# A change to a kernel

A Trainium2 kernel in raw Bass. Each change is traced through the code before it is run; then its result is given, and at the end why.

## The inputs

From the reference program:

~~~python
kernel_name = 'mk_audio_tower_d1_tok_audfeat768_r4_5dee88'
~~~

The reference program's inputs, by name, type and shape:

~~~text
x: float32 [64, 90, 250]
L0_tok_W: float32 [192, 1440]
L0_tok_b: float32 [192]
L0_attn_W_qkv: float32 [192, 576]
L0_attn_b_qkv: float32 [576]
L0_ffn_norm_scale: float32 [192]
L0_ffn_gate_w: float32 [16, 192]
L0_ffn_gate_b: float32 [16]
L0_ffn_mlp1_w: float32 [16, 768, 192]
L0_ffn_mlp1_b: float32 [16, 768]
L0_ffn_mlp2_w: float32 [16, 192, 384]
L0_ffn_mlp2_b: float32 [16, 192]
~~~

## The kernel

This version passes the check below. Parts that the changes do not touch are left out, as marked.

~~~python
from contextlib import ExitStack
import concourse.bass as bass
from concourse import mybir
F32 = mybir.dt.float32
F16 = mybir.dt.float16
I32 = mybir.dt.int32
U32 = mybir.dt.uint32
ALU = mybir.AluOpType
ACT = mybir.ActivationFunctionType
AX = mybir.AxisListType
CLIPS, CHANNELS, PATCH, SEQ = 64, 90, 16, 15
TOKENS = CLIPS * SEQ
TILES = 8
TT = TOKENS // TILES
FEAT = CHANNELS * PATCH
FC = 12
FK = FEAT // FC
GK = 128
GC = FEAT // GK
GR = FEAT - GC * GK
STRIPS = GK // GR
H = 192
HC = 2
HK = H // HC
E, K, I = 16, 4, 384
IC = I // 128
W1E = HC * 2 * I
W2E = IC * H
SLOTS = 128
SLOT_BITS = 7
MT = TOKENS * K // SLOTS + E - 1
PAIRS = TILES * K
AHEAD = 2
EPS = 1e-5
LIMIT, ALPHA = 7.0, 1.702
SCALE = 1.0 / float(H) ** 0.5
OFF_CLIP = -1.0e30
KA = 128
KB = H - KA
ROW = H + KB + E
BIAS = 2 * I + I
STAGE = BIAS + 2 * IC
WE = STAGE + IC * H
RING = 5
FIRST = (0, 2, 6, GC)
EARLY = TILES - 2
XG = 6
YS = 6
GETS = 5
STAGES = 3
SKIP = 4096.0
REST = 4
POOL_EVERY = 3
def audio_tower_kernel(nc, x, tok_w, tok_b, qkv_w, qk_b, v_b, norm_scale, gate_w, gate_b,
                       w1, b1, w2, b2, out):
    ctx = ExitStack()
    with ctx:
        def sb(name, shape, dt=F32):
            return ctx.enter_context(nc.sbuf_tensor(name, shape, dt))
        def sem(name):
            return ctx.enter_context(nc.semaphore(name))
        t_rows = nc.dram_tensor("t_rows", (TOKENS, ROW), F32).ap()
        w_sb = sb("w_sb", [128, E * WE])
        tokw = sb("tokw", [128, (GC + STRIPS) * H])
        tokw_sb = tokw[:, 0:GC * H].rearrange("p (c n) -> p c n", c=GC)
        tokw_rem = tokw[:, GC * H:(GC + STRIPS) * H].rearrange("p (c n) -> p c n", c=STRIPS)
        qkvw = sb("qkvw", [128, HC * (3 * H + 2)])
        qkvw_sb = qkvw[0:HK, :].rearrange("p (c n) -> p c n", c=HC)
        gatew_sb = sb("gatew_sb", [HK, HC, E])
        b2_sb = sb("b2_sb", [E, H])
        b1_sb = sb("b1_sb", [E, 2 * I])
        tokb_sb = sb("tokb_sb", [TT, H])
        vb_sb = sb("vb_sb", [TT, H])
        qkb_sb = sb("qkb_sb", [HK, 4])
        nscale_sb = sb("nscale_sb", [TT, H])
        gateb_sb = sb("gateb_sb", [TT, E])
        ident = sb("ident", [128, 128])
        clip_mask = sb("clip_mask", [TT, TT])
        before = sb("before", [TT, SLOTS], F16)
        ones = sb("ones", [TT, SLOTS], F16)
        iota_e = sb("iota_e", [TT, E])
        iota_s = sb("iota_s", [TT, SLOTS], F16)
        token_id = sb("token_id", [TT, TILES])
        lower = sb("lower", [E, TILES, E], F16)
        minus_half = sb("minus_half", [TT, 2])
        var_mult = sb("var_mult", [TT, 2])
        var_add = sb("var_add", [TT, 2])
        uc = sb("uc", [TT, 2, H])
        x_sb = sb("x_sb", [GK, RING * GC * TT])
        xrem_sb = sb("xrem_sb", [GK, TILES // STRIPS, TT])
        h = sb("h", [TT, TILES, H])
        hn_all = sb("hn_all", [128, TILES * H])
        hn = hn_all[0:TT, :].rearrange("p (i n) -> p i n", i=TILES)
        ln2_all = sb("ln2_all", [128, TILES * H])
        ln2 = ln2_all[0:TT, :].rearrange("p (i n) -> p i n", i=TILES)
        bn = sb("bn", [TT, TILES, 6])
        mv = sb("mv", [TT, TILES, 2])
        mv2 = sb("mv2", [TT, TILES, 2])
        var_eps = sb("var_eps", [TT, TILES])
        rstd = sb("rstd", [TT, TILES])
        var2 = sb("var2", [TT, TILES, 2])
        rstd2 = sb("rstd2", [TT, TILES, 2])
        hT = sb("hT", [HK, 2, HC, TT])
        tT = sb("tT", [HK, 2, HC, TT])
        key_all = sb("key_all", [128, 2 * HC * TT])
        key = key_all[0:HK, :].rearrange("p (b m t) -> p b m t", b=2, m=HC)
        fold = sb("fold", [HK, HC, H])
        fold_k = sb("fold_k", [HK, HC])
        fold_q = qkvw_sb[:, :, 3 * H + 1]
        fold_1 = sb("fold_1", [TT, 1])
        int_sb = key_all[:, 0:3 * 160].bitcast(I32).rearrange("p (a n) -> p a n", a=3)
        v = sb("v", [TT, 2, H + 1])
        sm = sb("sm", [TT, TT])
        nmax = sb("nmax", [TT, TILES])
        prob = sb("prob", [TT, TT])
        psums = sb("psums", [TT, TILES])
        rsum = sb("rsum", [TT, TILES])
        probT = sb("probT", [TT, TT])
        logits = sb("logits", [TT, TILES, E])
        top = sb("top", [TT, TILES, 8])
        topi = sb("topi", [TT, TILES, 8], U32)
        topif = sb("topif", [TT, TILES, K])
        nh = TILES * K * E
        hot = tokw[0:TT, 0:nh].rearrange("p (i k e) -> p i k e", i=TILES, k=K)
        prod = tokw[0:TT, nh:2 * nh].rearrange("p (i k e) -> p i k e", i=TILES, k=K)
        hot3 = tokw[0:TT, 0:nh].rearrange("p (c e) -> p c e", e=E)
        prod3 = tokw[0:TT, nh:2 * nh].rearrange("p (c e) -> p c e", e=E)
        mask = sb("mask", [TT, TILES, E], F16)
        dv = sb("dv", [TT, TILES, K])
        ev = sb("ev", [TT, TILES, K])
        es = sb("es", [TT, TILES])
        route = sb("route", [TT, TILES, K])
        comb = sb("comb", [TT, TILES, E])
        comb_prod = qkvw[0:TT, 0:K * TILES * E].rearrange("p (k i e) -> p k i e", k=K, i=TILES)
        combT = sb("combT", [E, TILES, TT])
        cnt_i = tokw[0:E, 2 * nh:2 * nh + 2 * TT].bitcast(I32).rearrange("p (a t) -> p a t", a=2)
        cnt_t = sb("cnt_t", [E, TT], F16)
        cnt_c = sb("cnt_c", [E, 1])
        upto = sb("upto", [E, E], F16)
        iota_c = sb("iota_c", [E, MT])
        ended = sb("ended", [E, MT], F16)
        o = K * TILES * E
        pos_i = qkvw[0:TT, o:o + 3 * PAIRS].bitcast(I32).rearrange("p (a c) -> p a c", a=3)
        pos_lo = qkvw[0:TT, o + 3 * PAIRS:o + 4 * PAIRS]
        pos_hi = qkvw[0:TT, o + 4 * PAIRS:o + 5 * PAIRS].bitcast(F16)[:, 0:PAIRS]
        owner = sb("owner", [1, 2 * MT + 6], I32)
        counts = sb("counts", [E, 2], F16)
        pad_now = sb("pad_now", [SLOTS, MT])
        get_row = sb("get_row", [SLOTS, MT], U32)
        put_row = sb("put_row", [SLOTS, MT], U32)
        xg_all = sb("xg_all", [SLOTS, XG * ROW])
        xg = [xg_all[:, c * ROW:(c + 1) * ROW] for c in range(XG)]
        ysb = [ln2_all[:, c * H:(c + 1) * H] for c in range(YS)]
        x_ring = x_sb[:, :].rearrange("p (r c t) -> p r c t", r=RING, c=GC)
        nl = PAIRS * SLOTS
        nr = PAIRS * MT
        o = STAGES * STAGE
        stage = [x_sb[:, c * STAGE:(c + 1) * STAGE] for c in range(STAGES)]
        lo = x_sb[:, o:o + nl // 2]
        lo_hot = x_sb[0:TT, o:o + nl // 2].bitcast(F16).rearrange("p (c s) -> p c s", c=PAIRS)
        glu = [lo[:, c * I:(c + 1) * I] for c in (0, 1)]
        gs = [lo[:, (2 + c) * I:(3 + c) * I] for c in (0, 1)]
        lin = lo[:, 4 * I:5 * I]
        o += nl // 2
        xT = [x_sb[:, o + c * 2 * SLOTS:o + (c + 1) * 2 * SLOTS].rearrange("p (c t) -> p c t", c=2) for c in (0, 1)]
        o = 2 * nh + 2 * TT
        hi = tokw[:, o:o + nr]
        hi_val = tokw[0:TT, o:o + nr].bitcast(F16).rearrange("p (c v m) -> p c v m", c=PAIRS, v=2)
        act_a = [hi[:, c * I:(c + 1) * I] for c in (0, 1)]
        bank = [ctx.enter_context(nc.psum_tensor(f"bank{n}", [128, 512], F32)) for n in range(8)]
        ps_emb = [bank[int(i == 1)][0:TT, 0:H] for i in range(TILES)]
        ps_bias = bank[7][:, 0:2 * IC * E].rearrange("p (q e) -> p q e", e=E)
        ps_hT = bank[2][0:HK, 0:HC * TT].rearrange("p (c t) -> p c t", c=HC)
        o = HC * (H + 1)
        ps_fold = bank[3][0:HK, 0:o].rearrange("p (c n) -> p c n", c=HC)
        ps_fold_k = bank[3][0:HK, o:o + HC]
        ps_fold_1 = bank[3][0:TT, o + HC:o + HC + 1]
        ps_key = bank[3][0:HK, 0:HC * TT].rearrange("p (c t) -> p c t", c=HC)
        ps_v = bank[4][0:TT, 0:H + 1]
        ps_s = bank[5][0:TT, 0:TT]
        ps_pT = bank[6][0:TT, 0:TT]
        ps_o = bank[7][0:TT, 0:H]
        late = [bank[int(i < TILES - 1)] for i in range(TILES)]
        ps_tT = [late[i][0:HK, 0:HC * TT].rearrange("p (c t) -> p c t", c=HC) for i in range(TILES)]
        ps_gate = [late[i][0:TT, HC * TT:HC * TT + E] for i in range(TILES)]
        ps_end = bank[7][0:E, 0:1]
        ps_owner = bank[7][0:1, 1:1 + MT]
        ps_first = bank[7][0:1, 1 + MT:1 + 2 * MT]
        ps_rank = bank[4][0:TT, 0:TILES * E]
        ps_cnt = bank[5][0:E, 0:TT]
        ps_rows = bank[6][0:SLOTS, 0:2 * MT]
        ps_cT = [bank[n][0:E, 0:4 * TT].rearrange("p (c t) -> p c t", c=4) for n in (0, 1)]
        ps_b2 = [bank[n][0:TT, 0:2 * H].rearrange("p (c t) -> p c t", c=2) for n in (3, 2, 4, 5)]
        ps_glu = [bank[n][:, 0:I] for n in (0, 1)]
        ps_lin = [bank[n][:, 0:I] for n in (7, 2)]
        ps_xT = bank[6][:, 0:2 * SLOTS].rearrange("p (c t) -> p c t", c=2)
        ps_y = [bank[n][:, 0:H] for n in (3, 4)]
        s_x = [sem(f"s_x{c}") for c in range(TILES)]
        s_xrem = sem("s_xrem")
        s_wrem = sem("s_wrem")
        s_first = [sem(f"s_first{n}") for n in range(len(FIRST) - 1)]
        s_small = sem("s_small")
        s_qkvw = sem("s_qkvw")
        s_w = sem("s_w")
        s_b1 = sem("s_b1")
        s_bias = sem("s_bias")
        s_biasc = sem("s_biasc")
        N_W = 2 * E + 2 * (E // REST)
        N_SMALL = 6
        s_tokb = sem("s_tokb")
        s_pool = sem("s_pool")
        s_const = sem("s_const")
        s_iotas = sem("s_iotas")
        s_emb = sem("s_emb")
        s_h = sem("s_h")
        s_stat = sem("s_stat")
        s_rstd = sem("s_rstd")
        s_hn = sem("s_hn")
        s_hT = sem("s_hT")
        s_hTc = sem("s_hTc")
# ... lines 221 to 259 left out
        s_b2 = sem("s_b2")
        s_b2c = sem("s_b2c")
        s_cntc = sem("s_cntc")
        s_one = sem("s_one")
# ... lines 264 to 275 left out
        s_base = sem("s_base")
        s_got = [sem(f"s_got{c}") for c in range(XG)]
        s_put = [sem(f"s_put{c}") for c in range(YS)]
        s_base_out = sem("s_base_out")
        s_landed = sem("s_landed")
        s_xT = sem("s_xT")
        s_xTc = sem("s_xTc")
        s_stage = sem("s_stage")
        s_up = sem("s_up")
        s_glu = sem("s_glu")
        s_silu = sem("s_silu")
        s_lin = sem("s_lin")
        s_a = sem("s_a")
        s_y = sem("s_y")
        s_yc = sem("s_yc")
        EXPERTS_EACH = 4
        def expert_numbers(engine, j):
            n = min(EXPERTS_EACH, MT - j)
            return nc.values_load_multi_w_load_instructions(owner[0:1, j:j + n], engines=[engine],
                                                            min_val=0, max_val=E - 1)[1]
        x_rows = x.rearrange("i p c t -> i (p c) t")
        x_main = x_rows[:, 0:GC * GK, :].rearrange("i (q c) t -> i q c t", c=GC)
        x_rest = x_rows[:, GC * GK:FEAT, :]
        tok_rows = tok_w.rearrange("p c n -> (p c) n")
        tok_main = tok_rows[0:GC * GK, :].rearrange("(q c) n -> q c n", c=GC)
        tok_rest = tok_rows[GC * GK:FEAT, :]
        w_blocks = w_sb[:, :].rearrange("p (e n) -> p e n", e=E)
        out_rows = out[0:TOKENS, :]
        block = ctx.enter_context(nc.Block())
        @block.sync
        def _(sp):
            for n in range(len(FIRST) - 1):
                c = slice(FIRST[n], FIRST[n + 1])
                sp.dma_start(x_ring[:, 0, c], x_main[0][:, c, :]).then_inc(s_first[n], 16)
            each = TILES // STRIPS
            for n in range(STRIPS):
                sp.dma_start(xrem_sb[n * GR:(n + 1) * GR, :, :],
                             x_rest[n * each:(n + 1) * each].rearrange("i q t -> q i t")).then_inc(s_xrem, 16)
            def load_tile(i):
                if i >= RING:
                    sp.wait_ge(s_emb, i - RING + 1)
                sp.dma_start(x_ring[:, i % RING], x_main[i]).then_inc(s_x[i], 16)
            def load_experts(e0):
                for part in range(2):
                    src = w1[e0:e0 + REST, KA // HC:HK, :].rearrange("e k (c q n) -> (k c) e q n", c=HC, q=2)
                    sp.dma_start(w_blocks[part * KB:(part + 1) * KB, e0:e0 + REST, 2 * I:BIAS],
                                 src[:, :, part, :]).then_inc(s_w, 16)
                for e in range(e0, e0 + REST):
                    sp.dma_start(w_blocks[:, e, 0:2 * I],
                                 w1[e, 0:KA // HC, :].rearrange("k (c n) -> (k c) n", c=HC)).then_inc(s_w, 16)
                    sp.dma_start(w_blocks[:, e, STAGE:WE], w2[e]).then_inc(s_w, 16)
            for i in range(1, RING):
                load_tile(i)
            for i in range(RING, TILES):
                load_experts(REST * (i - RING))
                load_tile(i)
            for e in range(REST * (TILES - RING), E, REST):
                load_experts(e)
            for i in range(TILES):
                sp.wait_ge(s_t, i + 1)
                rows = t_rows[i * TT:(i + 1) * TT, :]
                sp.dma_start(rows[:, 0:H], hn[:, i, :]).then_inc(s_trow, 16)
                sp.dma_start(rows[:, H:H + KB], hn[:, i, KA:H]).then_inc(s_trow, 16)
            sp.wait_ge(s_comb, 1)
            sp.dma_start(t_rows.rearrange("(i p) n -> p i n", p=TT)[:, :, H + KB:ROW],
                         comb[:, :, :]).then_inc(s_trow, 16)
            sp.wait_ge(s_b2c, 4)
            sp.dma_start(out_rows.rearrange("(i p) n -> p i n", p=TT), h[:, :, :]).then_inc(s_base_out, 16)
            sp.wait_ge(s_base_out, 16)
            sp.sem_inc(s_landed, 1)
            for j in range(MT):
                sp.wait_ge(s_put[j % YS], 16 * (j // YS + 1))
                sp.sem_inc(s_landed, 1)
        @block.gpsimd
        def _(pool):
            n = 0
            def link(ins):
                nonlocal n
                n += 1
                ins.then_inc(s_pool, 1)
                pool.wait_ge(s_pool, n)
# ... lines 357 to 373 left out
            g.affine_select(out=before[:, :], in_=before[:, :], compare_op=ALU.is_ge, fill=0.0, base=-1,
                            pattern=[[1, SLOTS]], channel_multiplier=-1).then_inc(s_const, 1)
            link(g.memset(lower[:, :, :], float(SLOTS)))
            g.affine_select(out=lower[:, :, :], in_=lower[:, :, :], compare_op=ALU.is_ge, fill=0.0, base=-1,
                            pattern=[[0, TILES], [1, E]], channel_multiplier=-1).then_inc(s_const, 1)
# ... lines 379 to 384 left out
            def root(i):
                pool.wait_ge(s_stat, i + 1)
                g.tensor_tensor(rstd[:, i:i + 1], var_eps[:, i:i + 1], minus_half[:, 0:1], ALU.pow).then_inc(s_rstd, 1)
            def v_bias(i):
                pool.wait_ge(s_hn, i + 1)
                g.tensor_tensor(h[:, i, :], h[:, i, :], vb_sb[:, :], ALU.add).then_inc(s_vb, 1)
            def root2(i):
                pool.wait_ge(s_var2, i + 1)
                g.tensor_tensor(rstd2[:, i, :], var2[:, i, :], minus_half[:, :], ALU.pow).then_inc(s_rms, 1)
            def add_norm2(i):
                pool.wait_ge(s_rms, i + 1)
                link(g.tensor_scalar(ln2[:, i, :], h[:, i, :], mv2[:, i, 0:1], rstd2[:, i, 0:1],
                                     ALU.subtract, ALU.mult))
                pool.wait_ge(s_u, i + 1)
                g.tensor_tensor(h[:, i, :], h[:, i, :], ln2[:, i, :], ALU.add).then_inc(s_base, 1)
# ... lines 400 to 422 left out
            pool.wait_ge(s_pos, 1)
            for c in range(POOL_EVERY - 1, PAIRS, POOL_EVERY):
                g.tensor_scalar(lo_hot[:, c, :], iota_s[:, :], pos_lo[:, c:c + 1], None,
                                ALU.is_equal).then_inc(s_hot_pool, 1)
            def gather(m):
                g.indirect_dma_start(out=xg[m % XG], out_offset=None, in_=t_rows,
                                     in_offset=bass.IndirectOffsetOnAxis(ap=get_row[:, m:m + 1], axis=0),
                                     ).then_inc(s_got[m % XG], 16)
            def scatter(m):
                after = pool.value_load(owner[0:1, MT + m:MT + m + 1], min_val=1, max_val=MT + 1)
                pool.wait_ge(s_yc, m + 1)
                pool.wait_ge(s_landed, after)
                g.indirect_dma_start(out=out_rows,
                                     out_offset=bass.IndirectOffsetOnAxis(ap=put_row[:, m:m + 1], axis=0),
                                     in_=ysb[m % YS], in_offset=None, compute_op=ALU.add,
                                     bounds_check=TOKENS - 1, oob_is_err=False,
                                     ).then_inc(s_put[m % YS], 16)
            pool.wait_ge(s_table, 1)
            pool.wait_ge(s_trow, 16 * (2 * TILES + 1))
            for m in range(GETS):
                gather(m)
            pool.wait_ge(s_table, 2)
            pool.wait_ge(s_owner, 2)
            for j in range(MT):
                if j + GETS < MT:
                    if j > 0:
                        pool.wait_ge(s_xT, j)
                        pool.wait_ge(s_yc, j)
                    gather(j + GETS)
                if j > 0:
                    scatter(j - 1)
            scatter(MT - 1)
        @block.scalar
        def _(act):
# ... lines 457 to 470 left out
            act.dma_start(b2_sb[:, :], b2).then_inc(s_small, 16)
            act.dma_start(b1_sb[:, :], b1[0]).then_inc(s_b1, 16)
            def copy_hT(i):
                act.wait_ge(s_hT, i + 1)
                if i >= 2:
                    act.wait_ge(s_v, i - 1)
                    act.wait_ge(s_s, i - 1)
                a.copy(hT[:, i % 2], ps_hT).then_inc(s_hTc, 1)
            def softmax(i):
                act.wait_ge(s_nmax, i + 1)
                if i >= 1:
                    act.wait_ge(s_pT, i)
                a.activation(prob[:, :], sm[:, :], ACT.Exp, bias=nmax[:, i:i + 1],
                             accum_out=psums[:, i:i + 1]).then_inc(s_prob, 1)
            def copy_pT(i):
                act.wait_ge(s_pT, i + 1)
                if i >= 1:
                    act.wait_ge(s_o, i)
                a.copy(probT[:, :], ps_pT).then_inc(s_pTc, 1)
            def copy_v(i):
                act.wait_ge(s_v, i + 1)
                if i >= 2:
                    act.wait_ge(s_o, i - 1)
                a.copy(v[:, i % 2, :], ps_v).then_inc(s_vc, 1)
            def copy_tT(i):
                act.wait_ge(s_tT, i + 1)
                if i >= 2:
                    act.wait_ge(s_gate, i - 1)
                a.copy(tT[:, i % 2], ps_tT[i]).then_inc(s_tTc, 1)
            act.wait_ge(s_fold, 1)
            a.copy(fold[:, :, :], ps_fold[:, :, 0:H]).then_inc(s_foldc, 1)
            a.activation(fold_k[:, :], ps_fold_k, ACT.Copy, scale=SCALE).then_inc(s_foldc, 1)
            a.activation(fold_q, ps_fold[:, :, H], ACT.Copy, scale=SCALE).then_inc(s_foldc, 1)
            a.activation(fold_1[:, :], ps_fold_1, ACT.Copy, scale=SCALE).then_inc(s_foldc, 1)
            copy_hT(0)
            for i in range(TILES + 3):
# ... lines 507 to 517 left out
            for n in range(2):
                act.wait_ge(s_cT, n + 1)
                a.activation(combT[:, 4 * n:4 * n + 4, :], ps_cT[n], ACT.Copy, scale=ALPHA).then_inc(s_cTc, 1)
            act.wait_ge(s_hi, 1)
            for i in range(TILES):
                c = slice(K * i, K * i + K)
                a.activation(hi_val[:, c, 0, :], hi_val[:, c, 1, :], ACT.Copy,
                             scale=token_id[:, i:i + 1]).then_inc(s_hi_val, 1)
            a.activation(fold_1[:, :], fold_1[:, :], ACT.Silu)
            act.wait_ge(s_owner, 2)
            act.wait_ge(s_biasc, 1)
            act.wait_ge(s_w, 16 * N_W)
            number = {}
            def stage_up(j):
                if j % EXPERTS_EACH == 0:
                    for n, e in enumerate(expert_numbers(a.engine, j)):
                        number[j + n] = e
                if j >= STAGES:
                    act.wait_ge(s_lin, j - STAGES + 1)
                a.copy(stage[j % STAGES], w_sb[:, bass.ds(number[j] * WE, STAGE)]).then_inc(s_stage, 1)
            def silu(j):
                act.wait_ge(s_glu, j + 1)
                if j >= 2:
                    act.wait_ge(s_a, j - 1)
                a.activation(gs[j % 2], glu[j % 2], ACT.Silu, scale=ALPHA).then_inc(s_silu, 1)
            def copy_y(j):
                act.wait_ge(s_y, j + 1)
                if j >= YS:
                    act.wait_ge(s_landed, j - YS + 2)
                a.activation(ysb[j % YS], ps_y[j % 2], ACT.Copy,
                             scale=xg[j % XG][:, bass.ds(number[j] + H + KB, 1)]).then_inc(s_yc, 1)
            for j in range(STAGES - 1):
                stage_up(j)
            for j in range(MT):
                if j + STAGES - 1 < MT:
                    stage_up(j + STAGES - 1)
                silu(j)
                if j > 0:
                    copy_y(j - 1)
            copy_y(MT - 1)
        @block.vector
        def _(dve):
            d = nc.vector
            n = 0
            def link(ins):
                nonlocal n
                n += 1
                ins.then_inc(s_dve, 1)
                dve.wait_ge(s_dve, n)
            d.memset(tokw_rem[:, :, :], 0.0).then_inc(s_one, 1)
            d.memset(counts[:, 0:1], 1.0)
            dve.wait_ge(s_iotas, 2)
            d.tensor_copy(iota_e[:, :], int_sb[0:TT, 0, 0:E])
            d.tensor_copy(iota_s[:, :], int_sb[0:TT, 0, 0:SLOTS])
            d.tensor_copy(token_id[:, :], int_sb[0:TT, 1, 0:TILES])
            d.tensor_copy(iota_c[:, :], int_sb[0:E, 0, 0:MT])
            dve.wait_ge(s_tokb, 16)
            def embed(i):
                dve.wait_ge(s_emb, i + 1)
                d.tensor_tensor(h[:, i, :], ps_emb[i], tokb_sb[:, :], ALU.add).then_inc(s_h, 1)
                dve.wait_ge(s_h, i + 1)
                link(d.bn_stats(bn[:, i, :], h[:, i, :]))
                link(d.bn_aggr(mv[:, i, :], bn[:, i, :]))
                d.tensor_scalar(var_eps[:, i:i + 1], mv[:, i, 1:2], EPS, None, ALU.add).then_inc(s_stat, 1)
            def normalise(i):
                dve.wait_ge(s_rstd, i + 1)
                d.tensor_scalar(hn[:, i, :], h[:, i, :], mv[:, i, 0:1], rstd[:, i:i + 1],
                                ALU.subtract, ALU.mult).then_inc(s_hn, 1)
            def scores(i):
                dve.wait_ge(s_s, i + 1)
                dve.wait_ge(s_vc, i + 1)
                if i >= 1:
                    dve.wait_ge(s_prob, i)
                d.scalar_tensor_tensor(out=sm[:, :], in0=ps_s, scalar=v[:, i % 2, H:H + 1], in1=clip_mask[:, :],
                                       op0=ALU.add, op1=ALU.add).then_inc(s_sm, 1)
                if i >= 1:
                    d.reciprocal(rsum[:, i - 1:i], psums[:, i - 1:i]).then_inc(s_rsum, 1)
                dve.wait_ge(s_sm, i + 1)
                d.tensor_reduce(nmax[:, i:i + 1], sm[:, :], AX.X, ALU.max, negate=True).then_inc(s_nmax, 1)
            def copy_key(i):
                dve.wait_ge(s_key, i + 1)
                if i >= 2:
                    dve.wait_ge(s_s, i - 1)
                d.scalar_tensor_tensor(out=key[:, i % 2], in0=ps_key, scalar=SCALE,
                                       in1=fold_k[:, :].unsqueeze(2).to_broadcast([HK, HC, TT]),
                                       op0=ALU.mult, op1=ALU.add).then_inc(s_keyc, 1)
            def add_gate_bias(j):
                dve.wait_ge(s_gate, j + 1)
                dve.wait_ge(s_rms, j + 1)
                d.scalar_tensor_tensor(out=logits[:, j, :], in0=ps_gate[j], scalar=rstd2[:, j, 1:2],
                                       in1=gateb_sb[:, :], op0=ALU.mult, op1=ALU.add).then_inc(s_logit, 1)
            def largest(j):
                dve.wait_ge(s_logit, j + 1)
                d.max(top[:, j, :], logits[:, j, :]).then_inc(s_top, 1)
            def their_experts(j):
                dve.wait_ge(s_top, j + 1)
                d.max_index(topi[:, j, :], top[:, j, :], logits[:, j, :]).then_inc(s_topi, 1)
# ... lines 615 to 638 left out
            def normalise2(i):
                dve.wait_ge(s_rms, i + 1)
                dve.wait_ge(s_u, i + 1)
                d.tensor_scalar(hn[:, i, :].rearrange("p (k c) -> p c k", c=HC),
                                uc[:, i % 2, :].rearrange("p (c k) -> p c k", c=HC),
                                rstd2[:, i, 1:2], None, ALU.mult).then_inc(s_t, 1)
# ... lines 645 to 647 left out
            def hots(lo, hi):
                c = slice(K * lo, K * hi)
                link(d.tensor_copy(topif[:, lo:hi, :], topi[:, lo:hi, 0:K]))
                link(d.tensor_tensor(hot3[:, c], topif[:, lo:hi, :].rearrange("p i k -> p (i k)").unsqueeze(2)
                                     .to_broadcast([TT, K * (hi - lo), E]),
                                     iota_e[:, :].unsqueeze(1).to_broadcast([TT, K * (hi - lo), E]), ALU.is_equal))
                with nc.allow_low_precision("counts of 0 and 1 are exact"):
                    d.tensor_reduce(mask[:, lo:hi, :], hot[:, lo:hi, :, :].rearrange("p i k e -> p i e k"), AX.X,
                                    ALU.add).then_inc(s_mask, 1)
# ... lines 657 to 661 left out
            dve.wait_ge(s_bias, 1)
            biases = w_blocks[:, :, BIAS:STAGE].rearrange("p e q -> p q e")
            d.tensor_copy(biases[:, 0:IC, :], ps_bias[:, 0:IC, :])
            d.tensor_scalar(biases[:, IC:2 * IC, :], ps_bias[:, IC:2 * IC, :], 1.0, None, ALU.add).then_inc(s_biasc, 1)
            for i in range(TILES + 2):
                if 1 <= i <= TILES:
# ... lines 668 to 701 left out
            dve.wait_ge(s_cnt, 1)
            link(d.tensor_scalar(cnt_i[:, 0, :], ps_cnt, float(SLOTS - 1), None, ALU.add))
            link(d.tensor_scalar(cnt_i[:, 1, :], cnt_i[:, 0, :], SLOT_BITS, None, ALU.arith_shift_right))
            d.tensor_copy(cnt_t[:, :], cnt_i[:, 1, :]).then_inc(s_cntc, 1)
# ... lines 706 to 709 left out
            with nc.allow_low_precision("whole numbers"):
                link(d.tensor_reduce(pos_i[:, 0, :], prod3, AX.X, ALU.add))
            d.tensor_scalar(pos_i[:, 1, :], pos_i[:, 0, :], SLOTS - 1, None, ALU.bitwise_and)
            link(d.tensor_scalar(pos_i[:, 2, :], pos_i[:, 0, :], SLOT_BITS, None, ALU.arith_shift_right))
            d.tensor_copy(pos_lo, pos_i[:, 1, :]).then_inc(s_pos, 1)
            link(d.tensor_copy(pos_hi, pos_i[:, 2, :]))
            d.tensor_tensor(hi_val[:, :, 1, :], pos_hi.unsqueeze(2).to_broadcast([TT, PAIRS, MT]),
                            iota_s[:, 0:MT].unsqueeze(1).to_broadcast([TT, PAIRS, MT]),
                            ALU.is_equal).then_inc(s_hi, 1)
            dve.wait_ge(s_end, 1)
            link(d.tensor_copy(cnt_c[:, :], ps_end))
            d.tensor_scalar(ended[:, :], iota_c[:, :], cnt_c[:, 0:1], None, ALU.is_ge).then_inc(s_ended, 1)
            for c in [c for c in range(PAIRS) if c % POOL_EVERY < POOL_EVERY - 1]:
                d.tensor_scalar(lo_hot[:, c, :], iota_s[:, :], pos_lo[:, c:c + 1], None,
                                ALU.is_equal).then_inc(s_hot, 1)
            dve.wait_ge(s_own, 1)
            d.tensor_scalar(owner[:, 0:MT], ps_owner, float(E - 1), None, ALU.min).then_inc(s_owner, 1)
            d.tensor_scalar(owner[:, MT:2 * MT], ps_first, 1.0, None, ALU.add).then_inc(s_owner, 1)
            dve.wait_ge(s_rows, 1)
            d.tensor_copy(get_row[:, :], ps_rows[:, 0:MT]).then_inc(s_table, 1)
            link(d.tensor_scalar(pad_now[:, :], ps_rows[:, MT:2 * MT], -SKIP, SKIP, ALU.mult, ALU.add))
            d.tensor_tensor(put_row[:, :], pad_now[:, :], ps_rows[:, 0:MT], ALU.add).then_inc(s_table, 1)
            dve.wait_ge(s_base, TILES)
            for q in range(4):
                dve.wait_ge(s_b2, q + 1)
                d.tensor_tensor(h[:, 2 * q:2 * q + 2, :], h[:, 2 * q:2 * q + 2, :], ps_b2[q],
                                ALU.add).then_inc(s_b2c, 1)
            def copy_xT(j):
                dve.wait_ge(s_xT, j + 1)
                d.tensor_copy(xT[j % 2], ps_xT).then_inc(s_xTc, 1)
            def clip(j):
                bias = stage[j % STAGES][:, BIAS:STAGE]
                dve.wait_ge(s_up, j + 1)
                for m in range(IC):
                    c = slice(m * SLOTS, (m + 1) * SLOTS)
                    ins = d.tensor_scalar(glu[j % 2][:, c], ps_glu[j % 2][:, c], bias[:, m:m + 1], LIMIT,
                                          ALU.add, ALU.min)
                ins.then_inc(s_glu, 1)
                if j > 0:
                    dve.wait_ge(s_a, j)
                for m in range(IC):
                    c = slice(m * SLOTS, (m + 1) * SLOTS)
                    ins = d.tensor_scalar(lin[:, c], ps_lin[j % 2][:, c], bias[:, IC + m:IC + m + 1], LIMIT + 1.0,
                                          ALU.add, ALU.min)
                ins.then_inc(s_lin, 1)
            def gated(j):
                dve.wait_ge(s_silu, j + 1)
                dve.wait_ge(s_lin, j + 1)
                if j >= 2:
                    dve.wait_ge(s_y, j - 1)
                d.scalar_tensor_tensor(out=act_a[j % 2], in0=lin, scalar=1.0 - LIMIT, in1=gs[j % 2],
                                       op0=ALU.max, op1=ALU.mult).then_inc(s_a, 1)
            copy_xT(0)
            copy_xT(1)
            for j in range(MT):
                clip(j)
                if j + 2 < MT:
                    copy_xT(j + 2)
                gated(j)
        @block.tensor
        def _(pe):
            t = nc.tensor
            def turn_h(i):
                pe.wait_ge(s_hn, i + 1)
                if i >= 1:
                    pe.wait_ge(s_hTc, i)
                for c in range(HC):
                    ins = t.transpose(ps_hT[:, c, :], hn[:, i, c * HK:(c + 1) * HK], ident[0:TT, 0:TT])
                ins.then_inc(s_hT, 1)
            def embed(i):
                if i >= 1:
                    pe.wait_ge(s_x[i], 16)
                if i >= 2:
                    pe.wait_ge(s_h, i if i > 2 else 1)
                for c in range(GC):
                    if i == 0 and c in FIRST:
                        pe.wait_ge(s_first[FIRST.index(c)], 32)
                    t.matmul(ps_emb[i], x_ring[:, i % RING, c, :], tokw_sb[:, c, :], start=(c == 0), stop=False)
                if i == 0:
                    pe.wait_ge(s_xrem, 16 * STRIPS)
                    pe.wait_ge(s_wrem, 16 * STRIPS)
                t.matmul(ps_emb[i], xrem_sb[:, i % (TILES // STRIPS), :], tokw_rem[:, i // (TILES // STRIPS), :],
                         start=False, stop=True).then_inc(s_emb, 1)
            def fold_weights():
                def product(dst, lhs, rhs):
                    for c in range(HC):
                        ins = t.matmul(dst, lhs(c), rhs(c), start=(c == 0), stop=(c == HC - 1))
                    return ins
# ... lines 798 to 804 left out
                pe.wait_ge(s_b1, 16)
                for q in range(2 * IC):
                    ins = t.transpose(ps_bias[:, q, :], b1_sb[:, q * 128:(q + 1) * 128], ident[0:E, 0:E])
                ins.then_inc(s_bias, 1)
            def keys(i):
                pe.wait_ge(s_hTc, i + 1)
                if i == 0:
                    pe.wait_ge(s_foldc, 4)
                if i >= 1:
                    pe.wait_ge(s_keyc, i)
                for m in range(HC):
                    for c in range(HC):
                        ins = t.matmul(ps_key[:, m, :], fold[:, c, m * HK:(m + 1) * HK], hT[:, i % 2, c, :],
                                       start=(c == 0), stop=(c == HC - 1))
                ins.then_inc(s_key, 1)
            def value(i):
                if i >= 1:
                    pe.wait_ge(s_vc, i)
                for c in range(HC):
                    ins = t.matmul(ps_v, hT[:, i % 2, c, :], qkvw_sb[:, c, 2 * H + 1:3 * H + 2],
                                   start=(c == 0), stop=(c == HC - 1))
                ins.then_inc(s_v, 1)
            def score(i):
                pe.wait_ge(s_keyc, i + 1)
                if i >= 1:
                    pe.wait_ge(s_sm, i)
                for c in range(HC):
                    ins = t.matmul(ps_s, key[:, i % 2, c, :], hT[:, i % 2, c, :],
                                   start=(c == 0), stop=(c == HC - 1))
                ins.then_inc(s_s, 1)
            def turn_p(i):
                pe.wait_ge(s_prob, i + 1)
                if i >= 1:
                    pe.wait_ge(s_pTc, i)
                t.transpose(ps_pT, prob[:, :], ident[0:TT, 0:TT]).then_inc(s_pT, 1)
            def context(i):
                pe.wait_ge(s_pTc, i + 1)
                pe.wait_ge(s_vc, i + 1)
                if i >= 1:
                    pe.wait_ge(s_h2, i)
                else:
                    pe.wait_ge(s_biasc, 1)
                t.matmul(ps_o, probT[:, :], v[:, i % 2, 0:H], start=True, stop=True).then_inc(s_o, 1)
            def turn_t(i):
                pe.wait_ge(s_u, i + 1)
                if 1 <= i < TILES - 1:
                    pe.wait_ge(s_logit, i)
                if i == TILES - 1:
                    pe.wait_ge(s_h, TILES)
                for c in range(HC):
                    ins = t.transpose(ps_tT[i][:, c, :], uc[:, i % 2, c * HK:(c + 1) * HK], ident[0:TT, 0:TT])
                ins.then_inc(s_tT, 1)
            def gate(i):
                pe.wait_ge(s_tTc, i + 1)
                for c in range(HC):
                    ins = t.matmul(ps_gate[i], tT[:, i % 2, c, :], gatew_sb[:, c, :],
                                   start=(c == 0), stop=(c == HC - 1))
                ins.then_inc(s_gate, 1)
            def count(lo, hi):
                for i in range(lo, hi):
                    ins = t.matmul(ps_cnt, mask[:, i, :], ones[:, 0:TT], start=(i == 0), stop=(i == TILES - 1))
                return ins
# ... lines 867 to 899 left out
            m2 = mask[:, :, :].rearrange("p i e -> p (i e)")
            t.matmul(ps_rank, before[:, 0:TT], m2, start=True, stop=False)
            for s in range(1, TILES):
                t.matmul(ps_rank[:, s * E:TILES * E], ones[:, 0:TT], m2[:, 0:(TILES - s) * E],
                         start=False, stop=False)
            pe.wait_ge(s_cntc, 1)
            t.matmul(ps_rank, cnt_t[:, :], lower[:, :, :].rearrange("p i e -> p (i e)"),
                     start=False, stop=True).then_inc(s_rank, 1)
            t.matmul(ps_end, upto[:, :], cnt_t[:, 0:1], start=True, stop=True).then_inc(s_end, 1)
            pe.wait_ge(s_comb, 1)
            pe.wait_ge(s_logit, TILES)
# ... lines 911 to 914 left out
            def bias2(q):
                pe.wait_ge(s_cTc, q // 2 + 1)
                for i in range(2):
                    ins = t.matmul(ps_b2[q][:, i, :], combT[:, 2 * q + i, :], b2_sb[:, :],
                                   start=True, stop=True)
                ins.then_inc(s_b2, 1)
            bias2(0)
            pe.wait_ge(s_ended, 1)
            t.matmul(ps_owner, counts[:, 0:1], ended[:, :], start=True, stop=True)
            t.matmul(ps_first, counts[:, 1:2], ended[:, :], start=True, stop=True).then_inc(s_own, 1)
            for c in range(PAIRS):
                if c % K == 0:
                    by_pool = (c + K) // POOL_EVERY
                    pe.wait_ge(s_hot, c + K - by_pool)
                    pe.wait_ge(s_hot_pool, by_pool)
                    pe.wait_ge(s_hi_val, c // K + 1)
                ins = t.matmul(ps_rows, lo_hot[:, c, :], hi_val[:, c, :, :],
                               start=(c == 0), stop=(c == PAIRS - 1))
            ins.then_inc(s_rows, 1)
            pe.wait_ge(s_pos, 1)
            for q in range(1, 4):
                bias2(q)
            def turn_x(j):
                pe.wait_ge(s_got[j % XG], 16 * (j // XG + 1))
                if j == 0:
                    pe.wait_ge(s_table, 2)
                else:
                    pe.wait_ge(s_xTc, j)
                for c in range(2):
                    ins = t.transpose(ps_xT[:, c, :], xg[j % XG][:, c * KA:(c + 1) * KA], ident[:, :])
                ins.then_inc(s_xT, 1)
            def up(j):
                pe.wait_ge(s_stage, j + 1)
                pe.wait_ge(s_xTc, j + 1)
                if j < 2:
                    pe.wait_ge(s_b2c, 2)
                w = stage[j % STAGES]
                x_t = xT[j % 2]
                outs = (ps_glu[j % 2], ps_lin[j % 2])
                for p in range(2):
                    for m in range(IC):
                        t.matmul(outs[p][:, m * SLOTS:(m + 1) * SLOTS], w[:, p * I + m * 128:p * I + (m + 1) * 128],
                                 x_t[:, 0, :], start=(m == 0), stop=False, skip_group_check=True)
                for m in range(IC):
                    for p in range(2):
                        r = slice(p * KB, (p + 1) * KB)
                        ins = t.matmul(outs[p][:, m * SLOTS:(m + 1) * SLOTS],
                                       w[r, 2 * I + m * 128:2 * I + (m + 1) * 128], x_t[r, 1, :],
                                       start=False, stop=True, skip_group_check=True)
                ins.then_inc(s_up, 1)
            number = {}
            def down(j):
                if j % EXPERTS_EACH == 0:
                    for n, e in enumerate(expert_numbers(t.engine, j)):
                        number[j + n] = e
                pe.wait_ge(s_a, j + 1)
                if j >= 2:
                    pe.wait_ge(s_yc, j - 1)
                else:
                    pe.wait_ge(s_b2c, 3)
                for c in range(IC):
                    ins = t.matmul(ps_y[j % 2], act_a[j % 2][:, c * SLOTS:(c + 1) * SLOTS],
                                   w_sb[:, bass.ds(number[j] * WE + STAGE + c * H, H)],
                                   start=(c == 0), stop=(c == IC - 1))
                ins.then_inc(s_y, 1)
            turn_x(0)
            pe.wait_ge(s_owner, 2)
            for j in range(MT):
                if j + 1 < MT:
                    turn_x(j + 1)
                up(j)
                if j > 0:
                    down(j - 1)
            down(MT - 1)
def kernel(**inputs):
    import numpy as np
    import concourse.bacc as bacc
    from concourse.bass_utils import run_bass_kernel_spmd
    a = {k: np.asarray(v) for k, v in inputs.items()}
    x = a["x"][:, :, :SEQ * PATCH].reshape(TILES, CLIPS // TILES, CHANNELS, SEQ, PATCH)
    x = x.transpose(0, 2, 4, 1, 3).reshape(TILES, FC, FK, TT).transpose(0, 2, 1, 3)
    w1 = a["L0_ffn_mlp1_w"].reshape(E, I, 2, HC, HK).transpose(0, 4, 3, 2, 1).reshape(E, HK, W1E)
    b1 = a["L0_ffn_mlp1_b"].reshape(E, I, 2).transpose(0, 2, 1).reshape(1, E, 2 * I)
    w2 = a["L0_ffn_mlp2_w"].reshape(E, H, IC, 128).transpose(0, 3, 2, 1).reshape(E, 128, W2E)
    w = a["L0_attn_W_qkv"]
    arrays = {
        "x": x,
        "tok_w": a["L0_tok_W"].reshape(H, FC, FK).transpose(2, 1, 0),
        "tok_b": a["L0_tok_b"].reshape(1, H),
        "qkv_w": np.concatenate([w[:, 0:H].T.reshape(HC, HK, H), w[:, H:2 * H].T.reshape(HC, HK, H),
                                 a["L0_attn_b_qkv"][H:2 * H].reshape(HC, HK, 1),
                                 w[:, 2 * H:].reshape(HC, HK, H)], axis=2).transpose(1, 0, 2),
        "qk_b": a["L0_attn_b_qkv"][:2 * H].reshape(4, HK).transpose(1, 0),
        "v_b": a["L0_attn_b_qkv"][2 * H:].reshape(1, H),
        "norm_scale": a["L0_ffn_norm_scale"].reshape(1, H),
        "gate_w": a["L0_ffn_gate_w"].reshape(E, HC, HK).transpose(2, 1, 0),
        "gate_b": a["L0_ffn_gate_b"].reshape(1, E),
        "w1": w1,
        "b1": b1,
        "w2": w2,
        "b2": a["L0_ffn_mlp2_b"],
    }
    arrays = {f"in_{k}": np.ascontiguousarray(v) for k, v in arrays.items()}
    nc = bacc.Bacc("TRN2", target_bir_lowering=False, num_devices=1)
    args = [nc.dram_tensor(k, v.shape, mybir.dt.from_np(v.dtype), kind="ExternalInput").ap()
            for k, v in arrays.items()]
    out = nc.dram_tensor("out", (TOKENS + SLOTS, H), F32, kind="ExternalOutput").ap()
    audio_tower_kernel(nc, *args, out)
    r = run_bass_kernel_spmd(nc, [arrays], core_ids=[0])
    return r.results[0]["out"][:TOKENS].reshape(CLIPS, SEQ, H)
~~~

## The check

Each version is built for the chip and then run in the instruction-level simulator with its race detector on. The run must end, and the outputs must be finite and agree with the reference within bounds. A version can fail by a data race, a semaphore race, a deadlock, NaN or inf, wrong values, a read of memory that it has not written, or a refusal by the build. The simulator fills memory that was never written with NaN and refuses most reads of bytes that still belong to an earlier tile. The race detector takes semaphore waits and drains, with what follows from them, as order. Queue order serves between TensorE's matmuls and transposes, except in the row-tile case below; on another engine it does not order a compute instruction's write after an earlier compute instruction's read, whatever the distance. It also counts as data races, when nothing orders them, two engines on one PSUM bank and 32-partition quadrant, reads included; two matmuls from different row tiles of one tiling mode into one bank and quadrant; and two Pool instructions in which different Q7 cores both read or both write the same 16 partitions, the cores being counted from each operand's start partition. A wait on an engine's compute instruction covers its earlier compute instructions. Most reads of SBUF or PSUM bytes last written under another tensor's name are refused, padding included.

## Change 1, to the kernel above

~~~diff
--- before.py
+++ after.py
@@ -44,10 +44,11 @@
 RING = 5
 FIRST = (0, 2, 6, GC)
 EARLY = TILES - 2
-XG = 6
+XG = 10
 YS = 6
-GETS = 5
-STAGES = 3
+GETS = 9
+STAGES = 4
+XTS = 4
 SKIP = 4096.0
 REST = 4
 POOL_EVERY = 3
@@ -86,7 +87,7 @@
         var_mult = sb("var_mult", [TT, 2])
         var_add = sb("var_add", [TT, 2])
         uc = sb("uc", [TT, 2, H])
-        x_sb = sb("x_sb", [GK, RING * GC * TT])
+        x_sb = sb("x_sb", [GK, max(RING * GC * TT, STAGES * STAGE + PAIRS * SLOTS // 2)])
         xrem_sb = sb("xrem_sb", [GK, TILES // STRIPS, TT])
         h = sb("h", [TT, TILES, H])
         hn_all = sb("hn_all", [128, TILES * H])
@@ -151,7 +152,7 @@
         xg_all = sb("xg_all", [SLOTS, XG * ROW])
         xg = [xg_all[:, c * ROW:(c + 1) * ROW] for c in range(XG)]
         ysb = [ln2_all[:, c * H:(c + 1) * H] for c in range(YS)]
-        x_ring = x_sb[:, :].rearrange("p (r c t) -> p r c t", r=RING, c=GC)
+        x_ring = x_sb[:, 0:RING * GC * TT].rearrange("p (r c t) -> p r c t", r=RING, c=GC)
         nl = PAIRS * SLOTS
         nr = PAIRS * MT
         o = STAGES * STAGE
@@ -161,8 +162,7 @@
         glu = [lo[:, c * I:(c + 1) * I] for c in (0, 1)]
         gs = [lo[:, (2 + c) * I:(3 + c) * I] for c in (0, 1)]
         lin = lo[:, 4 * I:5 * I]
-        o += nl // 2
-        xT = [x_sb[:, o + c * 2 * SLOTS:o + (c + 1) * 2 * SLOTS].rearrange("p (c t) -> p c t", c=2) for c in (0, 1)]
+        xT = [hn_all[:, c * 2 * SLOTS:(c + 1) * 2 * SLOTS].rearrange("p (c t) -> p c t", c=2) for c in range(XTS)]
         o = 2 * nh + 2 * TT
         hi = tokw[:, o:o + nr]
         hi_val = tokw[0:TT, o:o + nr].bitcast(F16).rearrange("p (c v m) -> p c v m", c=PAIRS, v=2)
@@ -191,10 +191,10 @@
         ps_rows = bank[6][0:SLOTS, 0:2 * MT]
         ps_cT = [bank[n][0:E, 0:4 * TT].rearrange("p (c t) -> p c t", c=4) for n in (0, 1)]
         ps_b2 = [bank[n][0:TT, 0:2 * H].rearrange("p (c t) -> p c t", c=2) for n in (3, 2, 4, 5)]
-        ps_glu = [bank[n][:, 0:I] for n in (0, 1)]
-        ps_lin = [bank[n][:, 0:I] for n in (7, 2)]
+        ps_glu = [bank[n][:, 0:I] for n in (0, 1, 5)]
+        ps_lin = [bank[n][:, 0:I] for n in (7, 2, 4)]
         ps_xT = bank[6][:, 0:2 * SLOTS].rearrange("p (c t) -> p c t", c=2)
-        ps_y = [bank[n][:, 0:H] for n in (3, 4)]
+        ps_y = bank[3][:, 0:H]
         s_x = [sem(f"s_x{c}") for c in range(TILES)]
         s_xrem = sem("s_xrem")
         s_wrem = sem("s_wrem")
@@ -544,14 +544,14 @@
                 act.wait_ge(s_y, j + 1)
                 if j >= YS:
                     act.wait_ge(s_landed, j - YS + 2)
-                a.activation(ysb[j % YS], ps_y[j % 2], ACT.Copy,
+                a.activation(ysb[j % YS], ps_y, ACT.Copy,
                              scale=xg[j % XG][:, bass.ds(number[j] + H + KB, 1)]).then_inc(s_yc, 1)
-            for j in range(STAGES - 1):
+            for j in range(STAGES):
                 stage_up(j)
             for j in range(MT):
-                if j + STAGES - 1 < MT:
-                    stage_up(j + STAGES - 1)
                 silu(j)
+                if j + STAGES < MT:
+                    stage_up(j + STAGES)
                 if j > 0:
                     copy_y(j - 1)
             copy_y(MT - 1)
@@ -736,20 +736,20 @@
                                 ALU.add).then_inc(s_b2c, 1)
             def copy_xT(j):
                 dve.wait_ge(s_xT, j + 1)
-                d.tensor_copy(xT[j % 2], ps_xT).then_inc(s_xTc, 1)
+                d.tensor_copy(xT[j % XTS], ps_xT).then_inc(s_xTc, 1)
             def clip(j):
                 bias = stage[j % STAGES][:, BIAS:STAGE]
                 dve.wait_ge(s_up, j + 1)
                 for m in range(IC):
                     c = slice(m * SLOTS, (m + 1) * SLOTS)
-                    ins = d.tensor_scalar(glu[j % 2][:, c], ps_glu[j % 2][:, c], bias[:, m:m + 1], LIMIT,
+                    ins = d.tensor_scalar(glu[j % 2][:, c], ps_glu[j % 3][:, c], bias[:, m:m + 1], LIMIT,
                                           ALU.add, ALU.min)
                 ins.then_inc(s_glu, 1)
                 if j > 0:
                     dve.wait_ge(s_a, j)
                 for m in range(IC):
                     c = slice(m * SLOTS, (m + 1) * SLOTS)
-                    ins = d.tensor_scalar(lin[:, c], ps_lin[j % 2][:, c], bias[:, IC + m:IC + m + 1], LIMIT + 1.0,
+                    ins = d.tensor_scalar(lin[:, c], ps_lin[j % 3][:, c], bias[:, IC + m:IC + m + 1], LIMIT + 1.0,
                                           ALU.add, ALU.min)
                 ins.then_inc(s_lin, 1)
             def gated(j):
@@ -759,12 +759,12 @@
                     dve.wait_ge(s_y, j - 1)
                 d.scalar_tensor_tensor(out=act_a[j % 2], in0=lin, scalar=1.0 - LIMIT, in1=gs[j % 2],
                                        op0=ALU.max, op1=ALU.mult).then_inc(s_a, 1)
-            copy_xT(0)
-            copy_xT(1)
+            for j in range(XTS):
+                copy_xT(j)
             for j in range(MT):
                 clip(j)
-                if j + 2 < MT:
-                    copy_xT(j + 2)
+                if j + XTS < MT:
+                    copy_xT(j + XTS)
                 gated(j)
         @block.tensor
         def _(pe):
@@ -943,23 +943,27 @@
                 for c in range(2):
                     ins = t.transpose(ps_xT[:, c, :], xg[j % XG][:, c * KA:(c + 1) * KA], ident[:, :])
                 ins.then_inc(s_xT, 1)
-            def up(j):
+            def up_128(j):
                 pe.wait_ge(s_stage, j + 1)
                 pe.wait_ge(s_xTc, j + 1)
-                if j < 2:
-                    pe.wait_ge(s_b2c, 2)
+                if j >= 3:
+                    pe.wait_ge(s_lin, j - 2)
+                elif j > 0:
+                    pe.wait_ge(s_b2c, 2 * j)
                 w = stage[j % STAGES]
-                x_t = xT[j % 2]
-                outs = (ps_glu[j % 2], ps_lin[j % 2])
+                outs = (ps_glu[j % 3], ps_lin[j % 3])
                 for p in range(2):
                     for m in range(IC):
                         t.matmul(outs[p][:, m * SLOTS:(m + 1) * SLOTS], w[:, p * I + m * 128:p * I + (m + 1) * 128],
-                                 x_t[:, 0, :], start=(m == 0), stop=False, skip_group_check=True)
+                                 xT[j % XTS][:, 0, :], start=(m == 0), stop=False, skip_group_check=True)
+            def up_64(j):
+                w = stage[j % STAGES]
+                outs = (ps_glu[j % 3], ps_lin[j % 3])
                 for m in range(IC):
                     for p in range(2):
                         r = slice(p * KB, (p + 1) * KB)
                         ins = t.matmul(outs[p][:, m * SLOTS:(m + 1) * SLOTS],
-                                       w[r, 2 * I + m * 128:2 * I + (m + 1) * 128], x_t[r, 1, :],
+                                       w[r, 2 * I + m * 128:2 * I + (m + 1) * 128], xT[j % XTS][r, 1, :],
                                        start=False, stop=True, skip_group_check=True)
                 ins.then_inc(s_up, 1)
             number = {}
@@ -968,23 +972,30 @@
                     for n, e in enumerate(expert_numbers(t.engine, j)):
                         number[j + n] = e
                 pe.wait_ge(s_a, j + 1)
-                if j >= 2:
-                    pe.wait_ge(s_yc, j - 1)
+                if j >= 1:
+                    pe.wait_ge(s_yc, j)
                 else:
-                    pe.wait_ge(s_b2c, 3)
+                    pe.wait_ge(s_b2c, 1)
                 for c in range(IC):
-                    ins = t.matmul(ps_y[j % 2], act_a[j % 2][:, c * SLOTS:(c + 1) * SLOTS],
+                    ins = t.matmul(ps_y, act_a[j % 2][:, c * SLOTS:(c + 1) * SLOTS],
                                    w_sb[:, bass.ds(number[j] * WE + STAGE + c * H, H)],
                                    start=(c == 0), stop=(c == IC - 1))
                 ins.then_inc(s_y, 1)
-            turn_x(0)
+            for j in range(XTS):
+                turn_x(j)
             pe.wait_ge(s_owner, 2)
-            for j in range(MT):
-                if j + 1 < MT:
-                    turn_x(j + 1)
-                up(j)
-                if j > 0:
-                    down(j - 1)
+            for j in range(0, MT, 2):
+                pair = range(j, min(j + 2, MT))
+                for m in pair:
+                    up_128(m)
+                    if m + 4 < MT and m >= 0:
+                        turn_x(m + 4)
+                    if m >= 3:
+                        down(m - 3)
+                for m in pair:
+                    up_64(m)
+            down(MT - 3)
+            down(MT - 2)
             down(MT - 1)
 def kernel(**inputs):
     import numpy as np
~~~

### Trace

1. The diff, hunk by hunk.
 - Constants: XG 6→10, GETS 5→9, STAGES 3→4, new XTS=4.
 - x_sb: width becomes the max of 6600 and 4·1158+2048.
 - x_ring: view limited to the first 6600 floats.
 - xT: four slots of 256 floats, now in hn_all instead of x_sb.
 - PSUM: ps_glu in banks 0, 1, 5; ps_lin in banks 7, 2, 4; ps_y single in bank 3.
 - Scalar: STAGES stages before the loop, then silu(j), stage_up(j+4), copy_y(j-1).
 - Vector: xT modulo 4, PSUM slots modulo 3, four copy_xT before the loop, copy_xT(j+4) inside it.
 - Tensor: up split into up_128 and up_64, waits on s_lin, s_b2c and s_yc changed, four turn_x up front, a loop over pairs, down three behind.

2. Sizes. MT = 3840/128+15 = 45, PAIRS = 32, STAGE = 1158, ROW = 272. x_sb is 6680 floats, 26720 B. Adding every printed sb() in declaration order:
 - w_sb 110976, tokw 11520, qkvw 4624: 127120.
 - gatew_sb through gateb_sb (128, 768, 3072, 768, 768, 16, 768, 64): 133472.
 - ident through var_add: 135608.
 - uc 1536, x_sb 26720, xrem_sb 960: 164824.
 - h, hn_all, ln2_all at 6144 each: 183256.
 - bn through rstd2 512, hT, tT, key_all 5760, fold 1536, fold_k and fold_1 12: 191076.
 - v 1544 through comb: 196492. combT 3840: 200332.
 - cnt_t through put_row: 201806. xg_all 10880: 212686 B.
 
 The usable space is about 208 KiB, or 212992 B. If each tensor is rounded up to 32 B the padding adds 306 B and gives exactly 212992 B. That fits with nothing to spare. The Trainium skill gives the limit only as approximate, so a small risk of a build refusal remains.

3. New views. stage[3] ends at float 4632, lo ends at 6680, and lin ends 1920 floats into lo, below 2048. xT needs 1024 of the 1536 floats of hn_all. All are in bounds and 4-byte aligned.

4. Does xT over hn_all race with the t_rows stores? The stores that read hn raise s_trow. Pool waits `s_trow, 16 * (2 * TILES + 1)`, which is 272, the total of all 17 stores, before any gather. The first copy_xT waits s_xT≥1, and turn_x(0) waits s_got[0]≥16, which follows that Pool wait. The chain orders the writes of hn_all after the reads. The PE reads of hn in turn_h also precede turn_x on the PE queue. No race here.

5. Gather slots. gather(j+9) reuses slot (j+9)%10 = (j-1)%10 and waits s_xT≥j and s_yc≥j, so turn_x(j-1) and copy_y(j-1) are both done. The nine initial gathers fill slots 0..8 and gather(9) takes slot 9. The slots are safe.

6. PSUM reuse. up_128(0) uses banks 0 and 7; up_128(1) uses banks 1 and 2 and waits s_b2c≥2, which covers q=1 in bank 2; up_128(2) uses banks 5 and 4 and waits s_b2c≥4, which covers q=2 and q=3. up_128(3) waits s_lin≥1, meaning clip(0) has read both banks of slot 0. down(0) in bank 3 waits s_b2c≥1, and down(j) waits s_yc≥j. Banks 0 and 1 (ps_cT) were last read by the scalar copies before its stage_up calls, and up_128 waits s_stage. These are covered.

7. Stage slots. stage_up(j+4) waits s_lin≥j+1, so clip(j) has read the biases of slot j%4. Its s_up≥j+1 wait places all up matmuls of row j before that point. silu(j) now goes first and needs s_glu and, for j≥2, s_a≥j-1, which gated(j-2) raises ahead of clip(j), so the scalar order introduces no cycle: clip(j) needs up(j), which needs stage j, already issued at trip j-4 or in the prologue.

8. Tail. The loop runs j=0,2,...,44; the last pair is only m=44, which issues down(41). down(42), down(43) and down(44) follow. All 45 rows get one down each.

9. Does the new PE order agree with the Vector order over turn_x and copy_xT? The unchanged head of turn_x(j) for j>0 is `pe.wait_ge(s_xTc, j)`. s_xTc is raised only by copy_xT.
 - PE prologue: turn_x(0) to turn_x(3) need s_xTc 0..3.
 - DVE prologue: copy_xT(0) to copy_xT(3), leaving s_xTc=4. These alternate with no cycle.
 - DVE then enters j=0: clip(0) starts with `dve.wait_ge(s_up, j + 1)`, s_up≥1. Only after it comes copy_xT(4).
 - PE, pair (0,1), m=0: up_128(0) needs s_stage≥1 and s_xTc≥1. turn_x(4) needs s_xTc≥4, which holds, so s_xT becomes 5.
 - PE, m=1: up_128(1) needs s_xTc≥2 and s_b2c≥2, which hold. `turn_x(m + 4)` is turn_x(5), which waits s_xTc≥5.

10. Who can bring s_xTc to 5? Only copy_xT(4), which DVE issues after clip(0). clip(0) needs s_up≥1. s_up is raised only by `ins.then_inc(s_up, 1)` at the end of up_64. up_64(0) sits in `for m in pair: up_64(m)`, after the first inner loop, so behind the turn_x(5) wait on the same PE queue. The cycle is: PE at turn_x(5) → copy_xT(4) → clip(0) → up_64(0) → PE past turn_x(5).

11. Could another path relieve it? The condition `m + 4 < MT and m >= 0` is true for m=1 (5<45), so the call is not skipped. No other instruction raises s_up or s_xTc in the printed code, and both semaphores belong to this expert phase only. The four xT slots do not help, because the wait guards the single ps_xT bank, and DVE is held before the copy. The split of up is what moved the s_up increment behind the second turn_x of a pair; before the change up(0) raised s_up before turn_x(2) came up.

12. The down side for completeness. down(0) at m=3 needs s_a≥1, that is gated(0) after clip(0) and up_64(0) of the first pair. gated(j) needs s_y≥j-1 and down(j-2), which is issued in time. This part would be free of a cycle; it is never reached.

13. Weighing. The cycle in steps 9 and 10 is met in the first pair on every schedule. The omitted lines lie before this phase or concern other functions and do not touch the order of these calls. The only rival is the tight space total of step 2, which fits by the figures available. The forecast is a deadlock: PE waits for s_xTc≥5 at 4, and DVE waits for s_up≥1 at 0.

Verdict before the run: it deadlocks (chance of passing: 2 in 100).

### Result

The version was refused by the build.

~~~text
AssertionError: ran out of SBUF while allocating tensor xg_all (dt.float32[128, 2720]); need 10880B, have 10732B (base=218612, top=229344)
  line 1033, in kernel: audio_tower_kernel(nc, *args, out)
  line 152, in audio_tower_kernel: xg_all = sb("xg_all", [SLOTS, XG * ROW])
  line 60, in sb: return ctx.enter_context(nc.sbuf_tensor(name, shape, dt))
~~~

## Trying a fix

Allocating `xg_all` needs 10880B, ten rows of 272 floats, but 229344 - 218612 leaves 10732B: 148B short. `XG = 10`, adding 4352B, and `x_sb`, adding 320B, set it off together. Step 2 took its estimated total as fitting. At least 148B must go, or 160B if `xg_all` starts on the next 32 B boundary. `pad_now`, 180B, is scratch between two Vector instructions, so it can take the unused tail of `tokw`: 1264 + 1440 = 2704, of 2880 floats. Ring depth and stages then stay.

The build refusal hides the cycle of steps 9 and 10: `turn_x(5)` precedes `up_64(0)`, on which `copy_xT(4)` depends. Issuing `turn_x` three rows ahead inside the pair loop, after three in the prologue, breaks it; all four `xT` slots and the grouping by pairs remain.

~~~diff
--- before.py
+++ after.py
@@ -147,5 +147,4 @@
         owner = sb("owner", [1, 2 * MT + 6], I32)
         counts = sb("counts", [E, 2], F16)
-        pad_now = sb("pad_now", [SLOTS, MT])
         get_row = sb("get_row", [SLOTS, MT], U32)
         put_row = sb("put_row", [SLOTS, MT], U32)
@@ -167,4 +166,5 @@
         hi = tokw[:, o:o + nr]
         hi_val = tokw[0:TT, o:o + nr].bitcast(F16).rearrange("p (c v m) -> p c v m", c=PAIRS, v=2)
+        pad_now = tokw[:, o + nr:o + nr + MT]
         act_a = [hi[:, c * I:(c + 1) * I] for c in (0, 1)]
         bank = [ctx.enter_context(nc.psum_tensor(f"bank{n}", [128, 512], F32)) for n in range(8)]
@@ -982,5 +982,5 @@
                                    start=(c == 0), stop=(c == IC - 1))
                 ins.then_inc(s_y, 1)
-            for j in range(XTS):
+            for j in range(XTS - 1):
                 turn_x(j)
             pe.wait_ge(s_owner, 2)
@@ -989,6 +989,6 @@
                 for m in pair:
                     up_128(m)
-                    if m + 4 < MT and m >= 0:
-                        turn_x(m + 4)
+                    if m + XTS - 1 < MT:
+                        turn_x(m + XTS - 1)
                     if m >= 3:
                         down(m - 3)
~~~

Removing `pad_now` frees 180B, or 192B with 32 B rounding, against 148B or 160B missing; about 32B remain. Its new bytes were last read by the embedding matmuls, which `s_rows` follows. `turn_x(m + 3)` needs `copy_xT(m + 2)`, behind `clip(m - 2)`, whose `up_64` lies in an earlier pair; rows 3 to 44 are each turned once. The risks are the thin space margin and a race in the new slots or across left-out lines; a pass is more likely. Chance of passing: 83 in 100.

The patched version passed the check.

The run confirms that the build accepts the patched version and the check passes it, with the ten-slot ring and the pairs kept; it was not run on a chip. The patch cures both faults. It gives up one row of `turn_x` lead, three in the prologue instead of four. Neither half was tested alone. The "unused tail of `tokw`" is free only after the embedding: `tokw_rem` holds it until then. That no left-out line uses those bytes afterwards cannot be read from the printed code; the pass bears it out.

## Why change 1 failed

The message gives the rule: a tensor must fit between base and top. By the message's base and top, `XG = 6` and the narrower `x_sb` before the change left 4524 B spare, or 4512 B if `xg_all` starts on a 32 B boundary.

A second rule decides the hidden fault: a wait must not stand on its queue ahead of the instruction that its own signal depends on. Before the change, `turn_x(3)` was the first to depend on `up(0)`, through `copy_xT(2)` and `clip(0)`, and `up(0)` stood ahead of it on the queue.

On a chip. The build refuses this version, so no program exists and nothing reaches a chip.

The trace in hindsight. Step 2 went wrong. Its sum, 212686 B, agrees with the printed sizes, but it set that sum against the Trainium skill's "≈208 KiB", taken as 212992 B, and concluded "That fits with nothing to spare". Its margin was 306 B before rounding and 0 after it, against an approximate limit and growth of 4672 B. That called for a serious refusal risk, not a small one.

Step 13 ranked the deadlock first, although a build refusal comes before any run.

The cycle of steps 9 to 11 follows from the code; the failing version never ran, so no run showed it. The patched version does not have it: with `turn_x(m + 3)` the first pair asks for at most `s_xTc` 4, which the Vector prologue reaches before `clip(0)`.

To carry over. When a change enlarges SBUF buffers and the printed sum ends within a few hundred bytes of the approximate usable size, give a build refusal a serious chance, and weigh it before any fault that needs the program to run. Such a sum can still fit: the patched version's, 212506 B, was accepted.
